# A change to a kernel

A Trainium2 kernel in raw Bass. Each change is traced through the code before it is run; then its result is given, and at the end why.

## The inputs

From the reference program:

~~~python
kernel_name = 'mk_xattn_seq_d2_seqx_r4_8b08bb'
~~~

The reference program's inputs, by name, type and shape:

~~~text
x: float32 [8, 112, 512]
ctx_2048: float32 [8, 375, 512]
mask_BxS2_bf1: bool [8, 375]
L0_xattn_ln1_w: float32 [512]
L0_xattn_ln1_b: float32 [512]
L0_xattn_q_w: float32 [512, 512]
L0_xattn_q_b: float32 [512]
L0_xattn_k_w: float32 [512, 512]
L0_xattn_k_b: float32 [512]
L0_xattn_v_w: float32 [512, 512]
L0_xattn_v_b: float32 [512]
L0_xattn_cproj_w: float32 [512, 512]
L0_xattn_cproj_b: float32 [512]
L0_xattn_ln2_w: float32 [512]
L0_xattn_ln2_b: float32 [512]
L0_xattn_fc_w: float32 [512, 2048]
L0_xattn_fc_b: float32 [2048]
L0_xattn_proj_w: float32 [2048, 512]
L0_xattn_proj_b: float32 [512]
L1_xattn_ln1_scale: float32 [512]
L1_xattn_ln1_offset: float32 [512]
L1_xattn_wq1: float32 [512, 2048]
L1_xattn_bq1: float32 [2048]
L1_xattn_wk1: float32 [512, 2048]
L1_xattn_bk1: float32 [2048]
L1_xattn_wv1: float32 [512, 2048]
L1_xattn_bv1: float32 [2048]
L1_xattn_wo1: float32 [2048, 512]
L1_xattn_bo1: float32 [512]
L1_xattn_bias_k1: float32 [1, 1, 16, 128]
L1_xattn_bias_v1: float32 [1, 1, 16, 128]
L1_xattn_ln2_scale: float32 [512]
L1_xattn_ln2_offset: float32 [512]
L1_xattn_wq2: float32 [512, 2048]
L1_xattn_bq2: float32 [2048]
L1_xattn_wk2: float32 [512, 2048]
L1_xattn_bk2: float32 [2048]
L1_xattn_wv2: float32 [512, 2048]
L1_xattn_bv2: float32 [2048]
L1_xattn_wo2: float32 [2048, 512]
L1_xattn_bo2: float32 [512]
L1_xattn_bias_k2: float32 [1, 1, 16, 128]
L1_xattn_bias_v2: float32 [1, 1, 16, 128]
L1_xattn_ln_mlp_scale: float32 [512]
L1_xattn_ln_mlp_offset: float32 [512]
L1_xattn_w_fc1: float32 [512, 2048]
L1_xattn_b_fc1: float32 [2048]
L1_xattn_w_fc2: float32 [2048, 512]
L1_xattn_b_fc2: float32 [512]
~~~

## The kernel

This version passes the check below. Parts that the changes do not touch are left out, as marked.

~~~python
from contextlib import ExitStack
import concourse.bass as bass
from concourse import mybir
F32 = mybir.dt.float32
F32R = mybir.dt.float32r
U8 = mybir.dt.uint8
ACT = mybir.ActivationFunctionType
ALU = mybir.AluOpType
AX_X = mybir.AxisListType.X
ds = bass.ds
P = 128
NB = 8
LQ = 112
LK = 375
KW = LK + 1
D = 512
DT = D // P
ROWS = NB * LQ
RT = ROWS // P
HALF = ROWS // 2
KEY_TILES = [(0, 128), (128, 128), (256, LK - 256)]
GROUPS = 4
PAIRS = NB // 2
QUADS = NB // 4
NT = 4
SUB0 = 4
# ... lines 27 to 46 left out
BAND = LQ // BANDS
# ... lines 48 to 66 left out
KEY, VALUE = "key", "value"
# ... lines 68 to 77 left out
class Place:
    def __init__(self, att, a, group, pair, parity, final=False):
# ... lines 80 to 83 left out
        self.final = final and self.swap
        self.head = all(isinstance(i, int) and i == 0 for i in (group, pair))
        blocks = a * GROUPS + group
        self.batch = att.batch0 + blocks * NB + self.b
# ... lines 88 to 90 left out
        self.unit = att.units_before(self.tile)
# ... lines 92 to 113 left out
    def key(self, t):
        if t < NT:
            return self, t
        return None if self.final else (self.next(), t - NT)
# ... lines 118 to 131 left out
def wait(eng, sem, value):
    if isinstance(value, int) and value <= 0:
        return
    eng.wait_ge(sem, value)
def build(nc, x_in, ctx_in, kd_in_all, mask_in, blocks_a, blocks_b, vec_a, vec_b, value_rows, value_bias_rows, row_bias, eye, out):
# ... lines 137 to 142 left out
    with ExitStack() as ctx:
# ... lines 144 to 148 left out
        ident = sb("ident", [P, P])
# ... lines 150 to 153 left out
        with ExitStack() as first_use:
# ... lines 155 to 158 left out
            prob_2 = passing("prob2", [P, LK])
        sums_hi = sb("sums_hi", [P, DT, 4 * HALF], F32R)
        with ExitStack() as first_use:
            act_t_lo = passing("act_t_lo", [P, DT, ROWS], F32R)
            ctx_raw = [passing(f"ctx_raw{i}", [P, 3 * D]) for i in range(2)]
            prob_3 = passing("prob3", [P, LK])
        sums_lo = sb("sums_lo", [P, DT, 4 * HALF], F32R)
        act_t, sums = [act_t_hi, act_t_lo], [sums_hi, sums_lo]
        with ExitStack() as first_use:
            shared = passing("shared", [P, SUB0 * 3 * LQ])
            mask_u8 = passing("mask_u8", [LQ, NB * LK], U8)
            key_add = passing("key_add", [LQ, LK])
# ... lines 171 to 177 left out
        q_by_layer = [[[q_all[:, (2 * i + h) * n:(2 * i + h + 1) * n] for h in range(2)] for i in range(2)]
                      for n in (NT * LQ, NT * P)]
# ... lines 180 to 182 left out
        prob_0 = [*prob, prob_2, prob_3]
        prob_t = [shared[:, 3 * LQ * i:3 * LQ * (i + 1)] for i in range(SUB0)]
        xhat = [shared[:, D * i:D * (i + 1)] for i in range(2)]
        ckd = sb("ckd", [P, DT, 2 * 3 * P], F32R)
# ... lines 187 to 192 stand in the diff
        o = [o_all[:, D * i:D * (i + 1)] for i in range(2)]
        o_head = [o_all[:, HALF * i:HALF * (i + 1)].rearrange("p (b r) -> p b r", b=4) for i in range(2)]
        stats = sb("stats", [P, RT, 6])
        mean_var = sb("mean_var", [P, RT, 2])
# ... lines 197 to 199 left out
        def bank(name):
            return ctx.enter_context(nc.psum_tensor(name, [P, 512], F32))
        ps_k, ps_v = bank("ps_k"), bank("ps_v")
        ps_s = [bank(f"ps_s{i}") for i in range(2)]
        ps_t = [bank(f"ps_t{i}") for i in range(2)]
        ps_o = [bank(f"ps_o{i}") for i in range(2)]
        ps_y = [ps_k, ps_v, *ps_o]
        ps_c = [ps_v, ps_o[1]]
        ps_s0, ps_t0, ps_o0 = [*ps_s, ps_t[1], ps_o[1]], ps_t[0], ps_o[0]
# ... lines 209 to 216 left out
        ln_stat, ln_agg, ln_std, ln_rstd, ln_xhat, ln_turn, ln_act, ln_hi, ln_lo = (
            sem("ln_" + n) for n in ("stat", "agg", "std", "rstd", "xhat", "turn", "act", "hi", "lo"))
# ... lines 219 to 224 left out
        v_mm, v_ev = sem("v_mm"), sem("v_ev")
# ... lines 226 to 237 left out
        s_mm, s_max, s_exp, s_rcp, s_norm = (sem("s_" + n) for n in ("mm", "max", "exp", "rcp", "norm"))
        key_masked = sem("key_masked")
        t_mm, t_ev, av_mm = sem("t_mm"), sem("t_ev"), sem("av_mm")
# ... lines 241 to 280 left out
        def pair_of(att, a, group, p, one_batch, final=False):
# ... lines 282 to 301 left out
            epilogue(Place(ATT1, a, GROUPS - 1, PAIRS - 1, 1, True))
        def fill(place, t, j):
            kind, *part = (FILL_FIRST if place.head and place.parity == 0 else FILL)[t][j]
            if kind == KEY:
# ... lines 306 to 320 stand in the diff
            last = place.before()
            if place.final and t >= 2:
                return {2: ((last, 0), (last, 1), (last, 2)), 3: ((last, 3),)}[t]
            if t >= 2:
                return () if last is None or outputs_here(place) else ((last, t - 2),)
            if last is None or last.before() is None:
                return ()
            return ((last.before(), 2 * t), (last.before(), 2 * t + 1)) if outputs_here(last) else ((last.before(), t + 2),)
# ... lines 329 to 343 left out
        def turned_heads(place, t):
            return place.unit + t - ATT1.unit0 - NT * place.a
# ... lines 346 to 349 left out
        def last_bank(t):
            return (ps_t[1], ps_k, ps_t[0], ps_t[1])[t]
# ... lines 352 to 356 left out
        def image(place):
            return extra[:, 0:BLOCKS * P] if place.head and place.parity == 0 else blocks[:]
# ... lines 359 to 430 left out
        def _(sp):
            def load_block(slot, n, columns=range(NT)):
# ... lines 433 to 435 left out
                for t in columns:
                    wait(sp, w_lo[slot], 4 * (n - 1) + t + 1)
                    part = slice(t * P, (t + 1) * P)
                    sp.dma_start(w_raw[slot][:, :, part], src[:, :, part]).then_inc(w_in[slot], 16)
            def ln(e, x0):
                wait(sp, bias_add, RT * e)
# ... lines 442 to 450 left out
            def load_context(place):
                wait(sp, cs_lo, DT * (place.batch - 1))
# ... lines 453 to 460 left out
            def load_by_key(place, d):
                wait(sp, c_mm, NT * (place.visit - 1) + d + 1)
                sp.sem_inc(sp_waited, 1)
                sp.dma_start(ckd[:, d, :].bitcast(F32), kd_scr[place.b, d]).then_inc(ck_in[d], 16)
            def contexts(att, a):
# ... lines 466 to 468 left out
                sp.wait_ge(ctx_out, 16 * NB)
# ... lines 470 to 670 left out
        def _(pool):
# ... lines 672 to 697 left out
            def context_lo(place):
                pool.wait_ge(cs_hi, place.batch + 1)
# ... lines 700 to 703 left out
            def whole_lo(place, chunks):
                pool.wait_ge(cs_hi, place.batch + 1)
# ... lines 706 to 715 left out
            def attend(a):
                def extra_key(place, t):
                    col = 16 * place.a + NT * place.group + t
                    wait(pool, s_mm, ATT1.units_before(place.tile + t - 1))
                    pool.sem_inc(pool_waited, 1)
                    pool.tensor_copy(k[t % 2][0][:, LK:KW], xk[0][:, ds(col, 1)])
                    pool.tensor_copy(k[t % 2][1][:, LK:KW], xk[1][:, ds(col, 1)]).then_inc(k_extra, 1)
# ... lines 723 to 766 left out
        def _(act):
            def split_hi(slot, n, subs, free):
# ... lines 769 to 771 left out
                for s in subs:
                    if free:
                        act.wait_ge(*free(s))
                    act.activation(w[slot][0][:, :, s * P:(s + 1) * P], w_raw[slot][:, :, s * P:(s + 1) * P],
                                   ACT.Identity).then_inc(w_hi[slot], 1)
            def deviation(e, r):
                act.wait_ge(ln_agg, RT * e + r + 1)
                if isinstance(e, int) and (e, r) == (0, 0):
                    act.wait_ge(warm, 1)
                act.sem_inc(act_waited, 1)
                act.activation(std[:, r:r + 1], mean_var[:, r, 1:2], ACT.Sqrt, bias=eps_column[:, 0:1]).then_inc(ln_std, 1)
            def scaled(e, r):
                act.wait_ge(ln_turn, RT * e + r + 1)
                wait(act, ln_lo, RT * e + r - 1)
                act.sem_inc(act_waited, 1)
                for c in range(DT):
                    last = act.activation(o[r % 2][:, c * P:(c + 1) * P], ps_t[r % 2][:, c * P:(c + 1) * P], ACT.Identity,
                                          bias=col_a[:, ds(C_LN + 8 * e + 4 + c, 1)],
                                          scale=col_a[:, ds(C_LN + 8 * e + c, 1)])
                last.then_inc(ln_act, 1)
# ... lines 792 to 814 left out
            def query(layer, a, group, slot, n, step, norm=None, between=None, pieces=range(2 * NT)):
                scale = float((HD1 if layer else HD0) ** -0.5)
                for i in pieces:
# ... lines 818 to 823 left out
                    wait(act, q_out[place], 16 * (stores_before(place, layer, a, group) + (i // 2 if between else half)))
                    act.sem_inc(act_waited, 1)
                    nr = QUERY_PARTS[layer][half][1]
                    row, bank = staged(place)[:, 0:nr], query_bank(i, between)[:, 0:nr]
                    if layer:
                        row, bank = without_spare(staged(place)), bank.rearrange("p (g e) -> p g e", e=BAND)
                    act.activation(row, bank, ACT.Identity, scale=scale,
# ... lines 831 to 841 left out
            def whole_hi(place):
                act.wait_ge(ct_in[place.parity], 16 * place.pairs + 16)
                hi, lo = (part[:, 0:DT * KW] for part in cs[place.parity])
                act.activation(hi, lo.bitcast(F32), ACT.Identity).then_inc(cs_hi, 1)
            def value_out(place, i):
                n = KEY_TILES[i][1]
                act.wait_ge(v_mm, 3 * place.batch + i + 1)
                wait(act, av_mm, place.tile - NT)
                act.activation(v[place.parity][0:n, i, :], ps_v[0:n, :], ACT.Identity).then_inc(v_ev, 1)
            def split_q(place):
                act.wait_ge(q_in[place.parity], 16 * place.same_parity + 16)
                halves = q_by_layer[place.att.layer][place.parity]
                act.activation(halves[0], halves[1].bitcast(F32), ACT.Identity).then_inc(q_hi, 1)
            def attend_first():
                def key_hi(place, t):
                    tile = place.tile + t
                    act.wait_ge(k_mm, tile + 1)
                    wait(act, s_mm, ATT0.units_before(tile - 1))
                    act.sem_inc(act_waited, 1)
                    act.activation(k[t % 2][0][:], key_bank(place, t)[:, 0:KW], ACT.Identity,
                                   bias=col_a[:, C_BK0 + t:C_BK0 + t + 1]).then_inc(k_hi, 1)
# ... lines 863 to 872 stand in the diff
                    act.wait_ge(av_mm, place.tile + t + 1)
                    act.activation(act_t[0][:, t, ds(place.b * LQ, LQ)], ps_o0[:, 0:LQ], ACT.Identity,
                                   bias=col_a[:, C_BV0 + t:C_BV0 + t + 1]).then_inc(o_ev, 1)
                def prologue(place):
                    split_q(place)
                    key_hi(place, 0)
                    key_hi(place, 1)
                    for j in range(SUB0):
                        exp(place, 0, j)
                        if j == 0:
                            value_out(place.next(), 0)
                def value_finished(place, t, j):
                    kind, part = fill(place, t, j)
                    if kind == VALUE and part[3] == DT:
# ... lines 887 to 909 stand in the diff
                    split_hi(1, place.block_b + 1, [s], lambda s: (v_mm, 3 * place.batch + 3))
                def mlp_part(place, s):
# ... lines 912 to 957 stand in the diff
                        if place.final:
                            final_tile(place, t)
                        else:
                            tile(place, t)
# ... lines 962 to 968 left out
            def attend(a):
                def key_hi(place, t):
                    tile = place.tile + t
                    act.wait_ge(k_mm, tile + 1)
                    wait(act, s_mm, ATT1.units_before(tile - 1))
                    act.sem_inc(act_waited, 1)
                    act.activation(k[t % 2][0][:, 0:LK], key_bank(place, t)[:, 0:LK], ACT.Identity,
                                   bias=col_b[:, ds(place.column((C_BK0, C_BK1), t), 1)]).then_inc(k_hi, 1)
                def turned_hi(place):
                    act.wait_ge(turned_in[place.parity], 64 * turned_of_parity(place) + 64)
                    act.activation(pt[place.parity][0][:], pt[place.parity][1][:].bitcast(F32),
                                   ACT.Identity).then_inc(t_hi, 1)
                def last_turned_hi(place, t):
# ... lines 982 to 984 left out
                    act.activation(last_place(0, place, t), last_turned(t), ACT.Identity).then_inc(last_hi, 1)
                def sum_hi(place, d):
# ... lines 987 to 989 left out
                    act.activation(sums[0][:, d, place.quarter * HALF:(place.quarter + 1) * HALF], ps_c[d % 2][:, 0:HALF],
                                   ACT.Identity).then_inc(c_hi, 1)
                def extra_term(place, t):
# ... lines 993 to 995 left out
                    wait(act, z_ev, NT * place.quads + t)
                    act.sem_inc(act_waited, 1)
                    act.activation(term.rearrange("p (g e) -> p g e", e=BAND), extra_b[:, t, :, 0:BAND], ACT.Identity,
                                   bias=col_b[:, ds(N_CB1 * place.a + C_BV1 + col, 1)],
                                   scale=extra_delta[:, ds(16 * place.a + col, 1)]).then_inc(z_term, 1)
                def exp(place, t):
                    buf = t % 2
                    act.wait_ge(s_max, place.unit + t + 1)
                    if place.final and t >= 2:
                        act.wait_ge(last_turn, NT * a + t - 1)
                    elif place.head and place.parity == 0 and t < 2:
                        wait(act, last_turn, NT * a)
                    else:
                        wait(act, block_turn, turned_heads(place, t) - 1)
                    act.activation(prob[buf][:, 0:KW], ps_s[buf][:, 0:KW], ACT.Exp,
                                   bias=max_neg[:, buf:buf + 1],
                                   accum_out=prob_sum[:, buf:buf + 1]).then_inc(s_exp, 1)
# ... lines 1013 to 1058 left out
                def epilogue(place):
                    sum_hi(place, 0)
                    act.wait_ge(p_in[0], 16 * (GROUPS * a + 1))
                    act.wait_ge(s_mm, place.unit + NT)
                    act.activation(first_outputs_early(early[0]), landing(0).rearrange("p (b t r) -> p b t r", t=NT, r=LQ),
                                   ACT.Identity).then_inc(early_hi, 1)
# ... lines 1065 to 1071 left out
            def outputs_hi(a, group, *free):
                for c in range(len(OUT_CHUNKS)):
                    act.wait_ge(p_in[c], 16 * (GROUPS * a + group + 1))
                    act.wait_ge(*free[min(c, len(free) - 1)])
                    act.activation(chunk_place(0, group, c), landed_chunk(group, c), ACT.Identity).then_inc(p_hi, 1)
# ... lines 1077 to 1097 left out
            def mlp(m, fg, e, x0, norm=None, before=None):
                na, nb = mlp_block(m, fg)
                def by_key_hi(fg, part):
                    parity, cols = part // 3, slice(part % 3 * D, (part % 3 + 1) * D)
                    if part % 3 == 0:
                        act.wait_ge(kd_in[parity], 16 * fg + 16)
                        wait(act, kd_out[parity], 32 * fg)
                    raw = ctx_raw[parity][:, cols].rearrange("p (d n) -> p d n", d=DT)
                    act.activation(by_key_place(parity, part % 3, 0), raw, ACT.Identity).then_inc(kd_hi, 1)
                for c, (r0, nr) in enumerate(MLP_CHUNKS):
                    for f in range(4):
# ... lines 1109 to 1111 left out
                        wait(act, h_lo, u - 1)
# ... lines 1113 to 1128 left out
                if norm is not None:
                    scaled(norm, 0)
                    scaled(norm, 1)
                    deviation(norm, 3)
                    deviation(norm, 4)
                    scaled(norm, 2)
                if norm is not None:
                    scaled(norm, 3)
                    scaled(norm, 4)
                    deviation(norm, 5)
                    deviation(norm, 6)
# ... lines 1140 to 1143 left out
        def _(dve):
# ... lines 1145 to 1164 left out
                dve.wait_ge(ln_std, RT * e + r + 1)
                dve.reciprocal(rstd[:, r:r + 1], std[:, r:r + 1]).then_inc(ln_rstd, 1)
            def normalized(e, r):
                dve.wait_ge(ln_rstd, RT * e + r + 1)
# ... lines 1169 to 1175 stand in the diff
                                  ALU.subtract, ALU.mult).then_inc(ln_xhat, 1)
            def halves(e, r):
                z = o[r % 2].rearrange("p (k n) -> p k n", k=DT)
                dve.wait_ge(ln_act, RT * e + r + 1)
                dve.tensor_copy(act_t[0][:, :, r * P:(r + 1) * P], z).then_inc(ln_hi, 1)
# ... lines 1181 to 1183 left out
            def columns():
                dve.wait_ge(vec_t, 1)
                dve.wait_ge(cleared, 2)
                dve.tensor_scalar(col_a[:, 0:NT], ps_t[0][:, 0:NT], float(HD0 ** -0.5), None, ALU.mult).then_inc(vec_ev, 1)
                dve.tensor_copy(col_a[:, NT:N_CA], ps_t[0][:, NT:N_CA]).then_inc(vec_ev, 1)
                by_layer = [t.rearrange("p (a c) -> p a c", a=2) for t in (col_b[:], ps_t[1][:, 0:P])]
# ... lines 1190 to 1198 left out
                dve.tensor_tensor(key_add[0:32, 0:P], prob[0][0:32, 2 * P:3 * P], prob[0][0:32, 3 * P:4 * P],
                                  ALU.subtract).then_inc(xv_diff, 1)
            def ln(e, x0):
                if isinstance(e, int) and e == 0:
# ... lines 1203 to 1227 left out
                    dve.tensor_copy(extra_delta[:], ps_s[0][:, 0:32]).then_inc(vec_ev, 1)
# ... lines 1229 to 1247 left out
            def first_context_lo(place):
                dve.wait_ge(cs_hi, place.batch + 1)
# ... lines 1250 to 1256 left out
            def split_q(place):
                dve.wait_ge(q_hi, place.batch + 1)
                hi, lo = q_by_layer[place.att.layer][place.parity]
                dve.tensor_tensor(lo, lo.bitcast(F32), hi, ALU.subtract).then_inc(q_lo, 1)
            def normalize(unit, p, col, before=skip, rows=slice(0, LQ)):
                dve.wait_ge(s_exp, unit + 1)
                dve.reciprocal(prob_rcp[rows, col:col + 1], prob_sum[rows, col:col + 1]).then_inc(s_rcp, 1)
                dve.wait_ge(s_rcp, unit + 1)
                before()
                dve.tensor_scalar(p[rows, 0:LK], p[rows, 0:LK],
                                  prob_rcp[rows, col:col + 1], None, ALU.mult).then_inc(s_norm, 1)
            def attend_first():
# ... lines 1269 to 1272 left out
                def mask_keys(place):
                    dve.tensor_scalar(key_add[:], mask_u8[:, ds(place.b * LK, LK)], -1.0, LARGEST,
                                      ALU.add, ALU.mult).then_inc(key_masked, 1)
                    dve.wait_ge(key_masked, place.batch + 1)
                def masked_maximum(place, t, j):
                    unit = place.unit + SUB0 * t + j
# ... lines 1279 to 1291 stand in the diff
                    dve.scalar_tensor_tensor(out=act_t[1][:, t, rows], in0=ps_o0[:, 0:LQ],
                                             scalar=col_a[:, C_BV0 + t:C_BV0 + t + 1], in1=act_t[0][:, t, rows],
                                             op0=ALU.add, op1=ALU.subtract).then_inc(o_lo, 1)
                def first_rows():
# ... lines 1296 to 1305 left out
                def prologue(place):
# ... lines 1307 to 1313 left out
                    for j in range(SUB0):
                        masked_maximum(place, 0, j)
                    for j in range(SUB0):
                        normalized_0(place, 0, j)
                def one_batch(place):
                    for t in range(NT):
                        following = place.key(t + 1)
                        for j in range(SUB0):
                            if following:
                                masked_maximum(*following, j)
                                if j == 3 and place.key(t + 2) and (place.final or t == 2):
                                    key_lo(*place.key(t + 2))
                                if j:
                                    normalized_0(*following, j - 1)
                                if j == 2 and not place.final and t != 2:
                                    key_lo(*place.key(t + 2))
# ... lines 1330 to 1335 left out
                            if (t, j) == (2, 0) and place.after(2):
                                wait(dve, k_mm, place.after(2).tile - NT)
# ... lines 1338 to 1354 left out
            def attend(a):
                def key_lo(place, t):
                    dve.wait_ge(k_hi, place.tile + t + 1)
                    dve.scalar_tensor_tensor(out=k[t % 2][1][:, 0:LK], in0=key_bank(place, t)[:, 0:LK],
                                             scalar=col_b[:, ds(place.column((C_BK0, C_BK1), t), 1)],
                                             in1=k[t % 2][0][:, 0:LK], op0=ALU.add, op1=ALU.subtract).then_inc(k_lo, 1)
                def maximum(place, t):
                    dve.wait_ge(s_mm, place.unit + t + 1)
                    dve.tensor_reduce(max_neg[:, t % 2:t % 2 + 1], ps_s[t % 2][:, 0:KW], AX_X, ALU.max,
                                      negate=True).then_inc(s_max, 1)
                def normalized_1(place, t):
# ... lines 1366 to 1374 left out
                    dve.wait_ge(s_norm, place.unit + t + 1)
                    if t == 0:
                        wait(dve, blocks_out, 16 * (turned_batches(place) - (place.head and place.parity)))
# ... lines 1378 to 1388 left out
                def output(place, t):
                    dve.wait_ge(z_mm, NT * place.quads + t + 1)
                    dve.wait_ge(z_term, NT * place.quads + t + 1)
                    wait(dve, z_out[t % 2], 16 * (2 * place.quads + t // 2))
# ... lines 1393 to 1454 left out
            def add_y(r, e, x0, bank=None):
                dve.wait_ge(y_mm, x0 + r + 1)
                dve.wait_ge(bias_add, RT * e + r + 1)
                wait(dve, x_add, x0 + r + 1 - RT)
                bank = bank or (ps_y[r % 4] if x0 else first_row_bank(r))
                dve.tensor_tensor(x[:, r, :], bank[:], x[:, r, :], ALU.add).then_inc(x_add, 1)
# ... lines 1461 to 1510 left out
            def mlp(m, fg, e, x0, norm=None, before=None):
                na, nb = mlp_block(m, fg)
                def hidden(c):
                    r0, nr = MLP_CHUNKS[c]
                    wait(dve, y_mm, x0)
# ... lines 1516 to 1548 left out
                hidden(0)
                hidden(1)
                add_chunk(0)
                add_chunk(1)
                if norm is not None:
                    halves(norm, 4)
                    norm_tail(norm, (5,))
            dve.memset(eps_column[:, 0:1], EPS).then_inc(cleared, 1)
            for i in range(2):
                last = dve.memset(ps_t[i][:], 0.0)
            last.then_inc(cleared, 1)
            schedule(dve, ln, contexts, query, attend_first, attend, project, mlp)
        @block.tensor
        def _(pe):
            def product(out, stationary, moving, first, last):
                (w_h, w_l), (m_h, m_l) = stationary, moving
                pe.matmul(out, w_h, m_h, start=first, stop=False)
                pe.matmul(out, w_h, m_l, start=False, stop=False)
                return pe.matmul(out, w_l, m_h, start=False, stop=last)
            def turn_row(e, r):
                pe.wait_ge(ln_xhat, RT * e + r + 1)
                wait(pe, ln_act, RT * e + r - 1)
                if isinstance(e, int) and e == 0:
                    pe.wait_ge(vec_ev, 4)
                for c in range(DT):
                    last = pe.transpose(ps_t[r % 2][:, c * P:(c + 1) * P], row_place(e, r)[:, c * P:(c + 1) * P], ident[:])
                last.then_inc(ln_turn, 1)
            def ln(e, x0):
                if isinstance(e, int) and e == 0:
# ... lines 1578 to 1580 left out
                    pe.transpose(ps_s[0][:, 0:32], key_add[0:32, 0:P], ident[0:32, 0:32]).then_inc(vec_t, 1)
# ... lines 1582 to 1587 left out
            def query_products(layer, slot, bank, t, half, part):
                r0, nr = QUERY_PARTS[layer][half]
                for c in range(*part):
                    last = product(bank[:, 0:nr], [w[slot][s][:, c, t * P:(t + 1) * P] for s in range(2)],
                                   [act_t[s][:, c, r0:r0 + nr] for s in range(2)], c == 0, c == DT - 1)
                if part[1] == DT:
                    last.then_inc(q_mm, 1)
# ... lines 1595 to 1599 left out
            def query(layer, a, group, slot, n, step, norm=None, between=None, pieces=range(2 * NT)):
                for i in pieces:
# ... lines 1602 to 1605 left out
                    wait(pe, q_act, 8 * step + i - (2 if between else 3))
                    if not layer and i == 1:
                        pe.wait_ge(v_ev, 3)
# ... lines 1609 to 1613 left out
            def context_ready(place):
                pe.wait_ge(cs_hi, place.batch + 1)
                if not place.att.layer:
                    pe.wait_ge(cs_lo, DT * place.batch + DT)
            def key(place, t, part=(0, DT)):
                if part[0] == 0:
                    if t == 0:
                        context_ready(place)
                    pe.wait_ge(w_lo[0], 4 * place.block_a + t + 1)
                    if two_key_banks(place, t) and not place.att.layer:
                        pe.wait_ge(q_act, 7)
                    wait(pe, k_lo, place.tile + t - (1 if two_key_banks(place, t) else 0))
                for c in range(*part):
                    if t == 0 and place.att.layer:
                        pe.wait_ge(cs_lo, DT * place.batch + c + 1)
                    last = product(key_bank(place, t)[:, 0:KW],
                                   [w[0][s][:, c, t * P:(t + 1) * P] for s in range(2)],
                                   [cs[place.parity][s][:, c * KW:(c + 1) * KW] for s in range(2)],
                                   c == 0, c == DT - 1)
                if part[1] == DT:
                    last.then_inc(k_mm, 1)
            def value(place, i, start=0, end=DT):
                if start == 0:
# ... lines 1637 to 1639 left out
                    wait(pe, v_ev, 3 * place.batch + i)
                k0, n = KEY_TILES[i]
                for c in range(start, end):
                    last = product(ps_v[0:n, :],
                                   [cs[place.parity][s][:, c * KW + k0:c * KW + k0 + n] for s in range(2)],
                                   [w[1][s][:, c, :] for s in range(2)], c == 0, c == DT - 1)
                if end == DT:
                    last.then_inc(v_mm, 1)
            def first_row(r, part=(0, NT)):
                if part[0] == 0:
                    pe.wait_ge(w_lo[1], 4 * B_O0 + 4)
                    pe.wait_ge(o_lo, NT * -(-(r + 1) * P // LQ))
                    if r == 0:
                        pe.wait_ge(t_ev, SUB0 * NT * (NB - 1) + SUB0)
                    elif r == 1:
                        pe.wait_ge(k_lo, NT * NB)
                    elif r == RT - 1:
                        pe.wait_ge(s_max, SUB0 * NT * NB)
                    else:
                        pe.wait_ge(x_add, r - 1)
                for t in range(*part):
                    last = product(first_row_bank(r)[:], [act_t[s][:, t, r * P:(r + 1) * P] for s in range(2)],
                                   [w[1][s][:, t, :] for s in range(2)], t == 0, t == NT - 1)
                if part[1] == NT:
                    last.then_inc(y_mm, 1)
            def attend_first():
                def score_quad(place, t):
                    pe.wait_ge(k_lo, place.tile + t + 1)
                    if t == 0:
                        pe.wait_ge(q_lo, place.batch + 1)
                    wait(pe, s_max, place.unit + SUB0 * t)
                    for i, (q_s, k_s) in enumerate(((0, 0), (0, 1), (1, 0))):
                        for j in range(SUB0):
                            rows = slice(HD0 * j, HD0 * (j + 1))
                            last = pe.matmul(ps_s0[j][0:LQ, 0:KW], q[place.parity][q_s][rows, t * LQ:(t + 1) * LQ],
                                             k[t % 2][k_s][rows, :], start=(i == 0), stop=(i == 2))
                            if i == 2:
                                last.then_inc(s_mm, 1)
# ... lines 1678 to 1690 stand in the diff
                        pe.wait_ge(v_ev, 3 * place.batch + 3)
                    wait(pe, o_lo, place.tile + t)
                    pe.wait_ge(t_ev, place.unit + SUB0 * (t + 1))
                    for i, n in enumerate(n for _, n in KEY_TILES):
                        for j in range(SUB0):
                            rows = slice(HD0 * j, HD0 * (j + 1))
                            last = pe.matmul(ps_o0[rows, 0:LQ],
                                             v[place.parity][0:n, i, t * P + rows.start:t * P + rows.stop],
                                             prob_t[j][0:n, i * LQ:(i + 1) * LQ], start=(i == 0), stop=(i == 2))
                    last.then_inc(av_mm, 1)
                def prologue(place):
                    pe.wait_ge(q_act, 8 - 2)
                    key(place, 0)
                    key(place, 1)
                    pe.wait_ge(q_act, 8)
                    score_quad(place, 0)
                    value(place.next(), 0)
                def one_batch(place):
                    for t in range(NT):
# ... lines 1710 to 1716 stand in the diff
                            if kind == VALUE:
                                value(*part)
                            if place.final and (t, j) in ROWS_FIRST:
                                r, half = ROWS_FIRST[t, j]
# ... lines 1721 to 1723 left out
            def attend(a):
                def scores(place, t):
                    unit, buf = place.unit + t, t % 2
                    pe.wait_ge(k_lo, place.tile + t + 1)
                    pe.wait_ge(k_extra, place.tile + t + 1 - ATT1.tile0)
                    wait(pe, s_exp, unit - 1)
                    product(ps_s[buf][:, 0:KW], [q_by_layer[1][place.parity][s][:, t * P:(t + 1) * P] for s in range(2)],
                            [k[buf][s][:] for s in range(2)], True, True).then_inc(s_mm, 1)
                def last_turned(place, t):
                    pe.wait_ge(s_norm, place.unit + t + 1)
                    if t == 3:
                        pe.wait_ge(last_lo, NT * a + 1)
                    for j, (k0, n) in enumerate(KEY_TILES):
                        last = pe.transpose(last_bank(t)[0:n, j * P:(j + 1) * P], prob[t % 2][:, k0:k0 + n], ident[:])
                    last.then_inc(last_turn, 1)
                def context_sum(place, d):
# ... lines 1740 to 1746 left out
                    for i in range(3):
                        if d == 0 and not place.final:
                            pe.wait_ge(t_lo, 3 * turned_batches(place) + i + 1)
                        last = product(ps_c[d % 2][:, 0:HALF], [key_rows(s, d, i) for s in range(2)],
                                       [key_columns(s, place, i) for s in range(2)], i == 0, i == 2)
                    last.then_inc(c_mm, 1)
                def head_output(place, t):
                    pe.wait_ge(w_lo[1], 4 * place.block_b + t + 1)
                    wait(pe, z_ev, NT * place.quads + max(t - 1, 0))
                    for c in range(DT):
                        if t == 0:
                            pe.wait_ge(c_lo, NT * place.visit + c + 1)
                        last = product(final_bank(place, t)[:, 0:HALF], [w[1][s][:, c, t * P:(t + 1) * P] for s in range(2)],
                                       [heads_view(sums[s][:, c, :], t) for s in range(2)], c == 0, c == DT - 1)
                    last.then_inc(z_mm, 1)
                def prologue(place):
                    def between(i):
# ... lines 1764 to 1767 left out
                        if i == 4:
                            pe.wait_ge(q_lo, place.batch + 1)
# ... lines 1770 to 1773 left out
                def one_batch(place):
                    for t in range(NT):
                        for head in heads(place, t)[0:1]:
                            head_output(quad_before(place), head)
                        if t == 2 and not place.final:
                            pe.wait_ge(q_lo, place.batch + 2)
# ... lines 1780 to 1801 left out
            def bank_read(r, x0):
                before = r - 4 if r >= 4 else (r + 4 if r + 4 < RT else r) - RT
                wait(pe, x_add, x0 + before + 1)
            def project_row(layer, group, slot, x0, r, outputs):
                bank_read(r, x0)
                for t in range(NT):
                    last = product(y_bank(layer, group, r)[:], [outputs[s][:, t, r * P:(r + 1) * P] for s in range(2)],
                                   [w[slot][s][:, t, :] for s in range(2)], t == 0, t == NT - 1)
                last.then_inc(y_mm, 1)
# ... lines 1811 to 1832 left out
            def mlp(m, fg, e, x0, norm=None, before=None):
                na, nb = mlp_block(m, fg)
                def up(c):
                    r0, nr = MLP_CHUNKS[c]
                    pe.wait_ge(ln_lo, RT * e + (r0 + nr) // P)
                    for f in range(4):
                        u = HIDDEN * (4 * m + fg) + 4 * c + f
                        pe.wait_ge(w_lo[0], 4 * na + f + 1)
                        wait(pe, h_act, u - 1)
                        for t in range(DT):
                            last = product(ps_s[f % 2][:, 0:nr], [w[0][s][:, t, f * P:(f + 1) * P] for s in range(2)],
                                           [act_t[s][:, t, r0:r0 + nr] for s in range(2)], t == 0, t == DT - 1)
                        last.then_inc(h_mm, 1)
                        for row in later_rows(before).get(f, ()) if c == 0 else ():
                            turn_row(before, row)
                def down(c):
# ... lines 1849 to 1853 left out
                    for i in range(nr // P):
                        r = r0 // P + i
                        bank_read(r, x0)
                        for f in range(4):
                            last = product(ps_y[r % 4][:], [hidden_place(c, f, s)[:, i * P:(i + 1) * P] for s in range(2)],
                                           [w[1][s][:, f, :] for s in range(2)], f == 0, f == 3)
                        last.then_inc(y_mm, 1)
# ... lines 1861 to 1869 left out
            pe.transpose(ps_t[1][:, 0:P], prob[0][:, P:2 * P], ident[:]).then_inc(vec_t, 1)
            schedule(pe, ln, skip, query, attend_first, attend, project, mlp)
def kernel(**inputs):
# ... lines 1873 to 1877 left out
    def blocks(weight):
# ... lines 1879 to 1922 left out
~~~

## The check

Each version is built for the chip and then run in the instruction-level simulator with its race detector on. The run must end, and the outputs must be finite and agree with the reference within bounds. A version can fail by a data race, a semaphore race, a deadlock, NaN or inf, wrong values, a read of memory that it has not written, or a refusal by the build. The simulator fills memory that was never written with NaN and refuses most reads of bytes that still belong to an earlier tile.

## Change 1, to the kernel above

~~~diff
--- before.py
+++ after.py
@@ -187,6 +187,7 @@
         early = [t[:, 0:DT * EARLY_ROWS].rearrange("p (t r) -> p t r", t=DT) for t in (cs[1][1], q_all)]
         pt = [[sb(f"pt{i}_{h}", [P, 3 * D], F32R) for h in ("hi", "lo")] for i in range(2)]
         blocks = sb("blocks", [P, BLOCKS * P])
+        prob_1 = [blocks[:, 3 * P * j:3 * P * (j + 1)] for j in range(SUB0)]
         extra_p = sb("extra_p", [P, 2 * NT])
         extra_delta = sb("extra_delta", [P, 32])
         o_all = sb("o", [P, 2 * D])
@@ -306,15 +307,12 @@
                 tile = place.key(t + 2)
                 return (KEY, (*tile, part)) if tile else (None, None)
             return (None, None) if place.final else (VALUE, (place.next(), *part))
-        def turn_bank(place, t, j):
-            return ps_v if place.final and t == 0 and j % 2 else ps_t0
+        def turn_bank(j):
+            return ps_s0[j - 1] if j else ps_t0
+        def prob_place(t, j):
+            return (prob_0, prob_1)[t % 2][j]
         def first_row_bank(r):
             return ps_o[1] if r == RT - 1 else (ps_v, ps_k)[r % 2]
-        def key_evicted(place, t, j):
-            if place.final:
-                return place.key(t + 2) if j == 2 and t < 2 else None
-            kind, part = fill(place, t, j)
-            return part[0:2] if kind == KEY and part[2][1] == DT else None
         def row_place(e, r):
             return prob[r][:, 0:D] if isinstance(e, int) and e == 1 and r < 2 else xhat[r % 2]
         def chunks(place, t):
@@ -863,10 +861,10 @@
                 def turned(place, t, j):
                     act.wait_ge(t_mm, place.unit + SUB0 * t + j + 1)
                     wait(act, av_mm, place.tile + t)
-                    act.activation(prob_t[j][:], turn_bank(place, t, j)[:, 0:3 * LQ], ACT.Identity).then_inc(t_ev, 1)
+                    act.activation(prob_t[j][:], turn_bank(j)[:, 0:3 * LQ], ACT.Identity).then_inc(t_ev, 1)
                 def exp(place, t, j):
                     act.wait_ge(s_max, place.unit + SUB0 * t + j + 1)
-                    act.activation(prob_0[j][0:LQ, 0:LK], prob_0[j][0:LQ, 0:LK], ACT.Exp,
+                    act.activation(prob_place(t, j)[0:LQ, 0:LK], prob_place(t, j)[0:LQ, 0:LK], ACT.Exp,
                                    bias=max_neg[0:LQ, j:j + 1], scale=-1.0,
                                    accum_out=prob_sum[0:LQ, j:j + 1]).then_inc(s_exp, 1)
                 def output_hi(place, t):
@@ -887,23 +885,19 @@
                         value_out(*part[0:2])
                 def tile(place, t):
                     following = place.key(t + 1)
+                    exp(*following, 0)
+                    if t == 2:
+                        value_finished(place, t, 0)
+                    exp(*following, 1)
+                    if t != 2:
+                        key_hi(*place.key(t + 2))
                     turned(place, t, 0)
+                    turned(place, t, 1)
+                    exp(*following, 2)
+                    turned(place, t, 2)
+                    turned(place, t, 3)
                     if t == 2:
-                        turned(place, t, 1)
-                        exp(*following, 0)
-                        value_finished(place, t, 0)
-                        turned(place, t, 2)
-                        exp(*following, 1)
-                        turned(place, t, 3)
                         key_hi(*place.key(t + 2))
-                    else:
-                        exp(*following, 0)
-                        turned(place, t, 1)
-                        exp(*following, 1)
-                        turned(place, t, 2)
-                        key_hi(*place.key(t + 2))
-                        turned(place, t, 3)
-                    exp(*following, 2)
                     exp(*following, 3)
                     value_finished(place, t, 3)
                 def projection_part(place, s):
@@ -912,46 +906,34 @@
                     split_hi(0, place.block_a + 1, [s], lambda s: (k_mm, place.tile + NT))
                 def final_tile(place, t):
                     following = place.key(t + 1)
+                    if t < 3:
+                        exp(*following, 0)
+                    if t < 2:
+                        projection_part(place, 2 * t)
+                    if t < 3:
+                        exp(*following, 1)
+                    if t == 1:
+                        projection_part(place, 3)
+                    if t < 2:
+                        key_hi(*place.key(t + 2))
+                    if t >= 2:
+                        mlp_part(place, 2 * t - 4)
                     turned(place, t, 0)
+                    turned(place, t, 1)
+                    if t < 3:
+                        exp(*following, 2)
+                    if t == 3:
+                        deviation(1, 0)
+                        deviation(1, 1)
+                    turned(place, t, 2)
+                    turned(place, t, 3)
+                    if t < 3:
+                        exp(*following, 3)
                     if t == 0:
-                        projection_part(place, 0)
-                        exp(*following, 0)
-                        turned(place, t, 1)
-                        exp(*following, 1)
-                        turned(place, t, 2)
-                        turned(place, t, 3)
-                        exp(*following, 2)
-                        key_hi(*place.key(t + 2))
-                        exp(*following, 3)
                         projection_part(place, 1)
-                    if t == 1:
-                        projection_part(place, 2)
-                        exp(*following, 0)
-                        turned(place, t, 1)
-                        projection_part(place, 3)
-                        exp(*following, 1)
-                        turned(place, t, 2)
-                        exp(*following, 2)
-                        key_hi(*place.key(t + 2))
-                        turned(place, t, 3)
-                        exp(*following, 3)
                     if t == 2:
-                        exp(*following, 0)
-                        turned(place, t, 1)
-                        exp(*following, 1)
-                        mlp_part(place, 0)
-                        turned(place, t, 2)
-                        exp(*following, 2)
-                        turned(place, t, 3)
-                        exp(*following, 3)
                         mlp_part(place, 1)
                     if t == 3:
-                        mlp_part(place, 2)
-                        turned(place, t, 1)
-                        deviation(1, 0)
-                        deviation(1, 1)
-                        turned(place, t, 2)
-                        turned(place, t, 3)
                         deviation(1, 2)
                 def one_batch(place):
                     for t in range(NT):
@@ -1169,7 +1151,7 @@
                 wait(dve, ln_turn, RT * e + r - 1)
                 if isinstance(e, int) and e == 1:
                     if r < 2:
-                        dve.wait_ge(t_mm, SUB0 * (NT * NB - 1) + r + 1)
+                        dve.wait_ge(t_mm, SUB0 * (NT * NB - 1))
                     else:
                         dve.wait_ge(av_mm, NT * NB)
                 dve.tensor_scalar(row_place(e, r), x[:, r, :], mean_var[:, r, 0:1], rstd[:, r:r + 1],
@@ -1279,13 +1261,13 @@
                     if (t, j) == (0, 0):
                         mask_keys(place)
                     dve.wait_ge(s_mm, unit + 1)
-                    wait(dve, t_mm, unit - SUB0 + 1)
+                    wait(dve, t_mm, unit - 2 * SUB0 + 1)
                     dve.sem_inc(dve_waited, 1)
-                    dve.tensor_tensor_reduce(out=prob_0[j][0:LQ, 0:LK], in0=ps_s0[j][0:LQ, 0:LK], in1=key_add[:],
+                    dve.tensor_tensor_reduce(out=prob_place(t, j)[0:LQ, 0:LK], in0=ps_s0[j][0:LQ, 0:LK], in1=key_add[:],
                                              scale=-1.0, scalar=LARGEST, op0=ALU.add, op1=ALU.min,
                                              accum_out=max_neg[0:LQ, j:j + 1]).then_inc(s_max, 1)
                 def normalized_0(place, t, j):
-                    normalize(place.unit + SUB0 * t + j, prob_0[j], j)
+                    normalize(place.unit + SUB0 * t + j, prob_place(t, j), j)
                 def output_lo(place, t):
                     rows = ds(place.b * LQ, LQ)
                     dve.wait_ge(o_ev, place.tile + t + 1)
@@ -1678,13 +1660,11 @@
                 def turn(place, t, j):
                     unit = place.unit + SUB0 * t + j
                     pe.wait_ge(s_norm, unit + 1)
-                    if place.final and (t, j) == (0, 1):
-                        pe.wait_ge(v_ev, 3 * place.batch + 3)
-                    else:
-                        wait(pe, t_ev, unit - 1 if place.final and t == 0 and j else unit)
+                    if j and place.key(t + 1):
+                        pe.wait_ge(s_max, unit + SUB0)
                     for i, n in enumerate(n for _, n in KEY_TILES):
-                        last = pe.transpose(turn_bank(place, t, j)[0:n, i * LQ:(i + 1) * LQ],
-                                            prob_0[j][0:LQ, i * P:i * P + n], ident[0:LQ, 0:LQ])
+                        last = pe.transpose(turn_bank(j)[0:n, i * LQ:(i + 1) * LQ],
+                                            prob_place(t, j)[0:LQ, i * P:i * P + n], ident[0:LQ, 0:LQ])
                     last.then_inc(t_mm, 1)
                 def weighted(place, t):
                     if t == 0:
@@ -1710,7 +1690,9 @@
                         if place.key(t + 1):
                             score_quad(*place.key(t + 1))
                         for j in range(SUB0):
-                            turn(place, t, j)
+                            if j == 2:
+                                for turned in range(SUB0):
+                                    turn(place, t, turned)
                             kind, part = fill(place, t, j)
                             if kind == KEY:
                                 key(*part)
~~~

### Trace

1. Hunks in order.
- `prob_1`: four SBUF views of `blocks`, columns 0:384, 384:768, 768:1152 and 1152:1536.
- `turn_bank(j)`: j=0 `ps_t[0]`, j=1 `ps_s[0]`, j=2 `ps_s[1]`, j=3 `ps_t[1]`. `prob_place` picks by t%2, and `key_evicted` goes.
- Act `turned` and `exp`: new bank and new place.
- Act `tile` and `final_tile`: reordered.
- `normalized`: `t_mm` wait becomes 4*31 = 124.
- Dve `masked_maximum`: `t_mm` wait becomes unit-7, output by parity. `normalized_0`: place by parity.
- Pe `turn`: `t_ev` and `v_ev` waits go, an `s_max` wait comes for j>0.
- Pe `one_batch`: the four turns run together at j==2.

2. Is each byte of `prob_1` written before it is read? `tensor_tensor_reduce` writes `[0:LQ, 0:LK]`, which is 112 by 375. `exp` reads the same region, `normalize` reads 0:LK, and `turn` reads i*128 to i*128+n, at most 256+119 = 375. The views are 384 wide, so they do not overlap. The dtype is F32 in SBUF, as for `prob_0`. The views need 1536 columns. `BLOCKS` is in a left-out line, so that bound and any early use of `blocks` stay undecided. The printed `image` belongs to the second attention.

3. Does the parity agree between writer and reader across batches? `place.key(4)` gives (next, 0), and the prologue uses t=0. With NT=4 the tiles alternate 0,1,0,1 and then 0. All three engines take `prob_place(t, j)` with the same t.

4. Can `masked_maximum` overwrite an unturned probability? Unit 8 (tile 2, j=0) reuses the buffer of unit 0 and waits `t_mm` >= 1, which is turn 0 finished. Unit 67 waits 60, so unit 59 is turned. Unit 127 waits 120, so unit 119 is turned. Units 0 to 7 ask for at most 0, and `wait` skips integer values there; the first place is recognised through `isinstance(i, int)`, so its values are static. Exact.

5. `max_neg`, `prob_sum` and `prob_rcp` still have one column per j. Does the weaker `t_mm` wait expose them? Take unit 4 against unit 0. Vector ran `normalized_0` for unit 0 before, and that waits `s_exp` >= 1, so the activation's read of `max_neg[:,0]` is over. The reciprocal of unit 0 is behind `s_rcp` before the maximum of unit 4. `exp` of unit 4 rewrites `prob_sum[:,0]` only after `s_max` >= 5. `prob_rcp` is read by the multiply of unit 0 and rewritten by the reciprocal of unit 4 on the same queue. The maximum of unit 4 lies between them, and that reciprocal waits for `s_exp`, which descends from this maximum. The Trainium skill calls Vector's queue strict FIFO, with the next operation held by the pipeline flush. The flush does not make a read-after-write safe, and this pair, a read followed by a write, rests on that `s_exp` wait.

6. Turn banks against scores. At tile t, `turn(t,1)` writes `ps_s[0]`, which holds score (t+1, 0). Its wait is unit+4: for t=0, j=1 that is `s_max` >= 5, the maximum of unit 4. For j=3 it is `s_max` >= 7, the maximum of unit 6 in `ps_t[1]`. A middle trip, unit 61, waits 65, the maximum of unit 64. In the final tile `place.key(4)` is None. There the banks hold scores 124 to 126, and `s_norm` >= 126 for turn j=1 follows the exp and maximum of unit 125, beyond 124. Vector is finished with each bank.

7. Is a turned block evicted before the next score or turn overwrites it? `weighted(t)` waits `t_ev` >= place.unit+4(t+1), and `score_quad(t+2)` comes in the next trip. The call of `weighted` is in left-out lines after the j loop. The trip begins with `score_quad`, so a call at the end of trip t precedes the next scores. With it, `turn(t+1,0)` on `ps_t[0]` also needs no wait of its own. Activation's read is complete, so no bank collision remains there.

8. Does a phase after attention meet the new banks? `first_row` uses `ps_v`, `ps_k` and `ps_o[1]`, none a turn bank now. Row 0 waits `t_ev` >= 116, beyond the `v_ev` wait in `weighted` at t=0. The last row's `ps_o[1]` held only scores, closed by `s_max` >= 128. `prob[0]` and `prob[1]` receive rows of e=1 after `t_mm` >= 124. Their last readers are turns 120 and 121, while tile 31 uses `prob_1`.

9. Deadlock, ordinary tile t=0. Pe issues the tile 1 scores, fills 0 and 1, then the turns. Turn 3 needs the maximum of (1,2). Vector reaches it after `normalized_0(1,0)`, which needs `exp(1,0)`, the first thing activation does. Then `exp(1,1)` and `key_hi` of tile 2 follow. Could `key_hi` block on a key that Pe finishes after the turns? The turns need only `s_norm` of tile 0 and three maxima. The third maximum precedes `normalized_0(1,1)` and `key_lo` in Vector's order, so Pe gets past the turns and `k_mm` comes. Activation then serves `turned` 0 to 3, and `weighted` passes.

10. Tile t=2. `value_finished(2,0)` stands before `exp(f,1)` and needs a value product of fill 0, issued before the turns. Vector's `key_lo` stands after maximum 3 and waits for `key_hi`, behind `turned(3)`. That needs turn 3, which needs maximum 2, already done. No cycle.

11. Final place. t=0 and t=1 follow step 9, with `key_lo` at j=3. `projection_part` and `mlp_part` wait on `v_mm` of a batch already computed and on `k_mm` tile+4, finished by the end of t=1. At t=3, `deviation(1,1)` precedes `turned` 2 and 3, but Pe issues its turns and rows without `t_ev`, so only `weighted(3)` waits. Could Vector wait, before maximum 2, for a first row that Pe issues at j>=2? That would close a cycle through turn 3. `ROWS_FIRST` and Vector's row lines are left out, so this is not decided and is no finding.

12. Other users of removed names: the printed lines show no call of `key_evicted`. The Pe loop variable `turned` is local and shadows nothing used there. The new `s_max` wait has one incrementing engine, and its values rise monotonically.

13. Weighing: the riskiest new access is the transpose into a score bank, closed by `s_max` >= unit+4 and by the `t_ev` wait in `weighted`. The buffer reuse is closed by `t_mm` >= unit-7. What remains open lies in unprinted row scheduling and in the early use of `blocks`. No printed line gives a fault, so the forecast is that the version passes.

Verdict before the run: it passes the check (chance of passing: 77 in 100).

### Result

The version read memory that it had not written, or went out of bounds.

~~~text
RuntimeError: Attempt to read data for psum tensor ps_s0 (id: 3) accessed memory that's partially uninitialized
~~~

## Trying a fix

The message names the PSUM tensor `ps_s0`, which is `ps_s[0]`, and a read that is only partly written. `turn_bank(1)` now returns that bank. `turn` transposes `KEY_TILES` into it: 128, 128 and 119 rows at columns 0:112, 112:224 and 224:336. The scores write only rows 0:112. `turned` reads `[:, 0:3 * LQ]`, so rows 119:128 of columns 224:336 are likely the unwritten part. The printed `memset` clears only `ps_t`; before the change `ps_t[0]` had full-row `turn_row` transposes and `ps_v` had full-row value products, and these hid the wide read. The new `turn_bank` line set it off, and `ps_s[1]` at j=2 has the same gap. A repair must stop reading those rows. Trimming `turned` mends every bank and adds no PSUM write that could meet early users of `ps_s`. `weighted` reads only `[0:n]`.

~~~diff
--- before.py
+++ after.py
@@ -862,5 +862,8 @@
                     act.wait_ge(t_mm, place.unit + SUB0 * t + j + 1)
                     wait(act, av_mm, place.tile + t)
-                    act.activation(prob_t[j][:], turn_bank(j)[:, 0:3 * LQ], ACT.Identity).then_inc(t_ev, 1)
+                    n = KEY_TILES[-1][1]
+                    act.activation(prob_t[j][:, 0:2 * LQ], turn_bank(j)[:, 0:2 * LQ], ACT.Identity)
+                    act.activation(prob_t[j][0:n, 2 * LQ:3 * LQ], turn_bank(j)[0:n, 2 * LQ:3 * LQ],
+                                   ACT.Identity).then_inc(t_ev, 1)
                 def exp(place, t, j):
                     act.wait_ge(s_max, place.unit + SUB0 * t + j + 1)
~~~

Both copies read exactly what the three transposes write, in each of the four banks. `t_ev` still rises once per unit, on the second copy; `scaled` already signals several activations through its last one. `weighted` reads rows 0:119 of the third block, so the rows left unwritten in `prob_t` have no printed reader. No space is added. What may still show is a fault the first one hid: the order of the unprinted final rows, or an early user of `blocks`. Chance of passing: 80 in 100.

The patched version passed the check.

The run passes with both copies limited to rows and columns that `turn` writes, so the patch cures the fault; a chip was not tried. It gives up the single copy: each unit now takes two activations. "A repair must stop reading those rows" is too strong, since writing them first, at the set-up `memset`, would also do. The concern about early users of `ps_s` rests only partly on left-out lines.

## Why change 1 failed

The deciding rule is the check's: a version fails by reading memory that it has not written. Before the change a fully written `ps_t[0]` protected the wide copy, and a fully written `ps_v` did for odd j in tile 0 of the final place. A chip would copy leftover PSUM contents that no printed product uses, so there the wide read would likely change no result.

The trace in hindsight. No step compared the extent that `turned` reads with the extent that `turn` writes. Step 2 asked who writes the bytes before the read, but only for `prob_1` in SBUF. Steps 6 and 7 treated the moved banks purely as ordering questions, and step 6 ended on "Vector is finished with each bank". That closes the ordering but does not show that a bank used for scores is fully written.

The clue in the printed code was the set-up `memset` over `ps_t` alone, against `ps_s0[j - 1]` as a new turn bank.

Step 13 therefore named the wrong risk: the access to examine was the full-height read of `ps_s[0]`, not the transpose into it. Its sentence "No printed line gives a fault" is false, since the printed `turned` line makes that read. The slot arithmetic of steps 4 and 6 recounts correctly, and the patched version passed with those waits unchanged.

Step 11 says of t=3 that Pe issues its rows without `t_ev`; earlier, `first_row` waits `t_ev` >= 116 for row 0, as step 8 says. That count is reached once tile 0 of the final place is turned and copied out, so this wait is not the fault.

To carry over. When a change moves a PSUM result to another bank, compare the partitions and columns of the copy-out with those the producer writes on its shortest tile, and check whether an initial memset or a full-height write covered the remainder in the old bank and in the new one.
